# A change to a kernel

A Trainium2 kernel in raw Bass. Each change is traced through the code before it is run; then its result is given, and at the end why.

## The inputs

The reference program's inputs, by name, type and shape:

~~~text
x: float32 [64, 128, 256]
adj: int32 [64, 128, 128]
L0_gnn_ln1_g: float32 [256]
L0_gnn_ln1_b: float32 [256]
L0_gnn_ln2_g: float32 [256]
L0_gnn_ln2_b: float32 [256]
L0_gnn_wq: float32 [256, 256]
L0_gnn_bq: float32 [256]
L0_gnn_wk: float32 [256, 256]
L0_gnn_bk: float32 [256]
L0_gnn_wv: float32 [256, 256]
L0_gnn_bv: float32 [256]
L0_gnn_wo: float32 [256, 256]
L0_gnn_bo: float32 [256]
L0_gnn_w1: float32 [256, 1024]
L0_gnn_b1: float32 [1024]
L0_gnn_w2: float32 [1024, 256]
L0_gnn_b2: float32 [256]
L1_gnn_Wq: float32 [256, 256]
L1_gnn_Wk: float32 [256, 256]
L1_gnn_Wv: float32 [256, 256]
L1_gnn_Wo: float32 [256, 256]
L1_gnn_bo: float32 [256]
L1_gnn_gamma: float32 [256]
L1_gnn_beta: float32 [256]
~~~

## The kernel

This version passes the check below. Parts that the changes do not touch are left out, as marked.

~~~python
import concourse.bass as bass
from concourse import mybir
from contextlib import ExitStack
GRAPHS, NODES, D = 64, 128, 256
HEADS = 8
HD = D // HEADS
HIDDEN = 4 * D
PER = 4
GROUPS = GRAPHS // PER + 1
TOK = PER * NODES
KT = D // 128
HT = HIDDEN // 128
HPT = 128 // HD
# ... lines 14 to 21 left out
def size(g):
    return 2 if isinstance(g, int) and g in (0, GROUPS - 1) else PER
def pairs(g):
    return range(size(g) // 2)
def graph0(g):
    return 0 if isinstance(g, int) and g == 0 else PER * g - 2
def pair0(g):
    return 0 if isinstance(g, int) and g == 0 else 2 * g - 1
def ln0(g):
    return 0 if isinstance(g, int) and g == 0 else 13 * g - 6
def ln_end(g):
    return ln0(g) + 3 * size(g) + 1
def is_last(g):
    return isinstance(g, int) and g == GROUPS - 1
# ... lines 36 to 39 left out
def build(nc, x, adj, ln1_g, ln1_b, ln2_g, ln2_b, wq, bq, wk, bk, wv, bv, wo, bo, w1, b1, w2, b2,
# ... lines 41 to 49 left out
    with ExitStack() as ctx:
        def sb(name, shape, dt=f32):
            return ctx.enter_context(nc.sbuf_tensor(name, shape, dt))
        def sem(name):
            return ctx.enter_context(nc.semaphore(name))
# ... lines 55 to 88 left out
        p_s = sb("p_s", [128, HPT, 4, NODES])
        neg_max = sb("neg_max", [128, HPT, 4])
        psum = sb("psum", [128, HPT, 4])
        rsum = sb("rsum", [128, HPT, 4])
# ... lines 93 to 98 left out
        x2 = sb("x2", [128, PER, D])
# ... lines 100 to 102 left out
        vo = sb("vo", [128, PER, D])
        p1 = sb("p1", [128, PER, NODES])
# ... lines 105 to 114 left out
        def by_blocks(g):
            return not (isinstance(g, int) and g < 2)
# ... lines 117 to 119 left out
        def blocks_done(g, q, r):
            return 4 * (pair0(g) - pair0(2) + q) + r + 1
# ... lines 122 to 134 left out
        l1_T = {"wq1": x1_b2[:, 0:KT, :], "wk1": x1_b2[:, KT:2 * KT, :], "wv1": x2[:, KT:2 * KT, :]}
        bv_cols = x1[:, KT, :].rearrange("p (t n) -> p t n", t=KT)
        lns = {n: dict(stats=sb(f"stats{n}", [128, PER, 6]), mv=sb(f"mv{n}", [128, PER, 2]),
                       ve=sb(f"ve{n}", [128, PER]), rstd=sb(f"rstd{n}", [128, PER])) for n in (1, 2, 3, 4)}
        def ln_of(n, g):
            return lns[4 if n == 3 and is_last(g) else n]
# ... lines 141 to 147 stand in the diff
                            t=(7, 4), s1=5, vo=(6,), p1=7, av1=(6,)),
                       dict(nx=(4, 7), k=(5, 6), q=(5, 4), v=(6, 4), av=(0, 2), wo=(1, 3)),
                       dict(nx=(7, 5), k=(5, 6), q=(5, 6)))
        l1_bank, l1_mm_bank = (4, 6, 5), (7, 4)
        def at(n, g):
            if isinstance(g, int) and g < len(first_banks):
# ... lines 154 to 180 left out
        pe_s, pe_pT, pe_av, pe_wo = sem("pe_s"), sem("pe_pT"), sem("pe_av"), sem("pe_wo")
        pe_n2T = sem("pe_n2T")
        pe_up, pe_down = sem("pe_up"), sem("pe_down")
# ... lines 184 to 187 left out
        act_k, act_q, act_v = sem("act_k"), sem("act_q"), sem("act_v")
        act_p, act_pT = sem("act_p"), sem("act_pT")
        act_attn, act_wo, dve_wo = sem("act_attn"), sem("act_wo"), sem("dve_wo")
        act_n2T = sem("act_n2T")
        act_h, act_h_hi = sem("act_h"), sem("act_h_hi")
        act_x2T, act_x2T_hi = sem("act_x2T"), sem("act_x2T_hi")
        act_t, act_vo = sem("act_t"), sem("act_vo")
        act_p1, act_p1T = sem("act_p1"), sem("act_p1T")
# ... lines 196 to 201 stand in the diff
        dve_n2T = sem("dve_n2T")
        dve_h = sem("dve_h")
        dve_x2 = sem("dve_x2")
        dve_x2T = sem("dve_x2T")
        dve_t, dve_vo = sem("dve_t"), sem("dve_vo")
        dve_s1, dve_r1 = sem("dve_s1"), sem("dve_r1")
# ... lines 208 to 222 left out
        def _(sp):
            def load_x(g):
                if not (isinstance(g, int) and g <= 1):
                    sp.wait_ge(ln_dve[1], ln0(g))
                    sp.wait_ge(pool_xbo, g)
                sp.dma_start(xs[:, 0:size(g), :], group_of(x, "n d", g)).then_inc(x_load, 16)
            def load_adj(g):
                sp.wait_ge(pool_bias, g)
                sp.dma_start(adj_i[:, 0:size(g), :], group_of(adj, "n k", g)).then_inc(adj_load, 16)
# ... lines 232 to 236 left out
            def store_blocks(g, q):
                sp.wait_ge(dve_blocks, blocks_done(g, q, HPT - 1))
                for a in range(NODES // 32):
                    sp.dma_start(parked[q].rearrange("r b j a x -> j (r b) a x")[:, :, a, :],
                                 pT[32 * a:32 * a + 32, :, :, :].rearrange("p r b x -> p (r b) x")).then_inc(park_store[q], 16)
            def load_blocks(g, q):
                for u in pairs(g):
                    sp.wait_ge(park_store[u], 64 * g - 64)
                sp.dma_start(pT_of[q][:, :, :, :].rearrange("p r a x -> p r (a x)"),
                             parked[q].rearrange("r b j a x -> (b j) r (a x)")).then_inc(park_load[q], 16)
            def load_row(dst, src, signal):
                sp.dma_start(dst[:, :], src.rearrange("(a d) -> a d", a=1).to_broadcast([128, D])).then_inc(signal, 16)
# ... lines 249 to 262 left out
            load_adj(1)
            for i in range(2):
                load_weight("w2", w2_raw[i], w2[HIDDEN // 2 * i:HIDDEN // 2 * (i + 1)])
            for dst, src in row_loads:
# ... lines 267 to 291 stand in the diff
                sp.dma_start(out[graph0(GROUPS - 2) + 2 * q:graph0(GROUPS - 2) + 2 * q + 2].rearrange("b n d -> n b d"),
                             y[:, of_pair(q), :]).then_inc(out_store, 16)
            for b in range(2):
                sp.wait_ge(dve_out, PER + b + 1)
                sp.dma_start(out[GRAPHS - 2 + b], home("y", GROUPS - 1)[:, b, :]).then_inc(out_store, 16)
            sp.wait_ge(out_store, 16 * (GROUPS + 2))
        @block.tensor
        def _(pe):
# ... lines 300 to 352 left out
            def l1_transpose(i):
                pe.wait_ge(w_load["l1"], L1_ALL)
                pe.wait_ge(*((dve_nxT, 4), (act_k, 4), (dve_h, 4))[i])
# ... lines 356 to 372 left out
                    last.then_inc(pe_l1_mm, 1)
            def norm_transpose(g):
                if isinstance(g, int) and g == 2:
# ... lines 376 to 382 stand in the diff
                    last.then_inc(pe_nxT, 1)
            def project_k(g, m):
                if isinstance(g, int) and g <= 2:
# ... lines 386 to 406 left out
            def project_v(g, q):
                if q == 0:
                    pe.wait_ge(dve_nxT, 2 * g + 2)
                if isinstance(g, int) and g == 1:
                    pe.wait_ge(*((act_l1, 2), (dve_h, 3))[q])
                elif isinstance(g, int) and g == 2 and q == 1:
                    pe.wait_ge(act_p1T, 1)
                elif not (isinstance(g, int) and g < 3):
                    pe.wait_ge(*((dve_x1, pair0(g) - 1), (dve_vo, g - 2))[q])
                for b in (2 * q, 2 * q + 1):
                    for t in range(KT):
                        last = mm3(bank[at("v", g)[q]][:, row(b)], both(nxT, ALL, t, nodes(b)), both(wv_p, ALL, t),
                                   t == 0, t == KT - 1)
                last.then_inc(pe_v, 1)
            def scores(g, q):
                if q == 0:
                    pe.wait_ge(act_k, 2 * g + 2)
# ... lines 424 to 430 stand in the diff
                    pe.wait_ge(dve_x1, pair0(g))
                else:
                    pe.wait_ge(act_pT, 2 * pair0(g) + 2)
                    pe.wait_ge(dve_pT, 2 * pair0(g) + 2)
                for place in range(4):
                    b, t = 2 * q + place // 2, place % 2
                    for r in range(HPT):
                        part = slice(HD * r, HD * r + HD)
# ... lines 439 to 441 left out
            def p_transpose(g, q):
                for r in range(HPT):
                    pe.wait_ge(dve_p, 4 * (pair0(g) + q) + r + 1)
                    for place in range(4):
                        last = tr(bank[r][:, nodes(place)], p_s[:, r, place, :], ident[:, :])
                    last.then_inc(pe_pT, 1)
            def attend(g, q):
                if by_blocks(g):
                    pe.wait_ge(park_load[q], 16 * g - 16)
                else:
                    pe.wait_ge(act_pT, 2 * (pair0(g) + q) + 2)
                    pe.wait_ge(dve_pT, 2 * (pair0(g) + q) + 2)
                pe.wait_ge(act_v, pair0(g) + q + 1)
                for place in range(4):
                    b, t = 2 * q + place // 2, place % 2
                    for r in range(HPT):
                        last = mm(bank[at("av", g)[q]][HD * r:HD * r + HD, nodes(place)], v[:, b, HPT * t + r, :],
                                  pT_part(g, q, r, place), start=True, stop=True, tile_position=(0, HD * r))
                last.then_inc(pe_av, 1)
            def out_project(g, q):
                if isinstance(g, int) and g == 0:
                    pe.wait_ge(dve_wo, 1)
                pe.wait_ge(dve_attn, pair0(g) + q + 1)
                for b in range(2):
                    for t in range(KT):
                        last = mm3(bank[at("wo", g)[q]][:, row(b)], both(avT_of[q], ALL, 2 * b + t), both(wo_p, ALL, t),
                                   t == 0, t == KT - 1)
                last.then_inc(pe_wo, 1)
            def n2_transpose(g, B):
# ... lines 471 to 478 stand in the diff
                        last = tr(bank[at("n2", g)[t]][:, nodes(b)], nx[:, b, 128 * t:128 * t + 128], ident[:, :])
                    last.then_inc(pe_n2T, 1)
            def mlp_up(g, j, A):
                if j == 0:
                    pe.wait_ge(dve_n2T, 2 * g + 2)
                if is_last(g):
                    if j >= 4:
                        pe.wait_ge(dve_h, HT * g + j - 3)
# ... lines 487 to 491 left out
                elif j == 2:
                    pe.wait_ge(dve_y, graph0(g) - 2 if not isinstance(g, int) or g > 1 else graph0(g))
# ... lines 494 to 497 left out
                elif j >= 4:
                    pe.wait_ge(dve_h, HT * g + j - 3)
# ... lines 500 to 503 left out
            def mlp_down(g, q, graphs=(0, 1)):
                if q == 0 and graphs[0] == 0:
                    pe.wait_ge(dve_h, HT * g + (7 if isinstance(g, int) and g == 0 else 5))
                for b in [2 * q + i for i in graphs]:
                    for i in range(HT):
                        j = hidden(g, i)
                        if b == 0:
                            pe.wait_ge(dve_h, HT * g + i + 1)
                        last = mm3(bank[at("down", g)[q]][:, row(b)], both(hT, ALL, j, nodes(b)), both(w2_p, ALL, j),
                                   i == 0, i == HT - 1)
                if graphs[-1] == 1:
                    last.then_inc(pe_down, 1)
            def last_down(g, b, tiles):
                if b == 0 and tiles[0] == 0:
                    pe.wait_ge(dve_h, HT * g + 5)
                for j in tiles:
                    if b == 0:
                        pe.wait_ge(dve_h, HT * g + j + 1)
# ... lines 522 to 525 left out
            def x2_transpose(g):
                pe.wait_ge(dve_x2, pair0(g) + (size(g) if is_last(g) else size(g) // 2))
                if isinstance(g, int) and g == 0:
                    pe.wait_ge(dve_lo, SPLIT["vo1"])
                for t in range(KT):
                    for b in range(size(g)):
                        last = tr(bank[at("x2", g)[t]][:, nodes(b)], home("x2", g)[:, b, 128 * t:128 * t + 128], ident[:, :])
# ... lines 533 to 547 stand in the diff
                    for t in range(KT):
                        last = mm(bank[at("s1", g)][:, nodes(b)], home("tT", g)[:, t, nodes(b)], home("x2T_f", g)[:, t, nodes(b)],
                                  start=(t == 0), stop=(t == KT - 1))
                last.then_inc(pe_s1, 1)
            def vo_project(g, q, P):
                if isinstance(g, int) and g == 0:
# ... lines 554 to 561 stand in the diff
                                   t == 0, t == KT - 1)
                last.then_inc(pe_vo, 1)
            def p1_transpose(g):
                pe.wait_ge(act_p1, graph0(g) + size(g))
                if isinstance(g, int) and g == GROUPS - 2:
# ... lines 567 to 587 left out
            def turn(gp, ga, gb):
# ... lines 589 to 592 left out
                mlp_up(gb, 7, True)
                project_k(gp, 0)
# ... lines 595 to 614 stand in the diff
                if size(gp) > 2:
                    project_v(gp, 1)
# ... lines 617 to 622 left out
            def first_turn():
# ... lines 624 to 631 left out
                pe.wait_ge(dve_x1, 2)
# ... lines 633 to 648 left out
                out_project(1, 1)
                project_q(2, 1)
# ... lines 651 to 663 stand in the diff
                mlp_up(gb, 4, True)
                attend(ga, 0)
                mlp_up(gb, 5, True)
                mlp_up(gb, 6, True)
                out_project(ga, 0)
# ... lines 669 to 671 left out
                mlp_down(gb, 1)
                for j in range(4):
                    mlp_up(ga, j, False)
                x2_transpose(gb)
                for j in range(4, HT):
# ... lines 677 to 683 stand in the diff
                last_down(ga, 1, range(2, HT))
                pe.wait_ge(dve_vo, gb)
                attend1(gb, 0)
                x2_transpose(ga)
                vo_project(gb, 1, False)
# ... lines 689 to 695 stand in the diff
                attend1(ga, 0)
            pe.wait_ge(pool_ident, 2)
# ... lines 698 to 739 left out
        def _(act):
            run = nc.scalar.activation
# ... lines 742 to 760 left out
            def layer1_high(k):
                w, scale = ((qk1_p, SCALE1), (vo1_p, 1.0))[k]
                act.wait_ge(pe_l1_mm, 1 + k)
                run(w[0][:, :, :], bank[l1_mm_bank[k]][:, :].rearrange("p (m d) -> p m d", m=KT), ACT.Copy,
                    scale=scale).then_inc(act_hi, 1)
            def l1_copy(i, n):
                act.wait_ge(pe_l1, 1 + i)
                run(l1_T[n], bank[l1_bank[i]][:, :].rearrange("p (c d) -> p c d", c=KT), ACT.Identity).then_inc(act_l1, 1)
# ... lines 769 to 772 left out
            def k_copy(g, t):
# ... lines 774 to 778 left out
                run(kT[:, t, toks(g)], bank[at("k", g)[t]][:, toks(g)], ACT.Identity, bias=cols["bk"][:, t:t + 1]).then_inc(act_k, 1)
            def q_copy(g, t):
                act.wait_ge(pe_q, 2 * g + t + 1)
                run(qT[:, t, toks(g)], bank[at("q", g)[t]][:, toks(g)], ACT.Identity, bias=cols["bq"][:, t:t + 1]).then_inc(act_q, 1)
            def v_copy(g, q):
                act.wait_ge(pe_v, pair0(g) + q + 1)
                act.wait_ge(pe_av, pair0(g) - 1 if q == 0 and not (isinstance(g, int) and g < 2) else pair0(g))
                identity(v[:, of_pair(q), :, :],
# ... lines 787 to 794 stand in the diff
                act.wait_ge(pe_pT, 4 * (pair0(g) + q) + r + 1)
                run(pT_of[q][:, r, :, :], bank[r][:, :].rearrange("p (h n) -> p h n", h=4), ACT.Identity).then_inc(act_pT, 1)
            def high_wo():
                act.wait_ge(w_load["wo"], 16)
                run(wo_p[0][:, :, :], raw["wo"], ACT.Copy).then_inc(act_wo, 1)
            def attn_high(g, q):
                act.wait_ge(pe_av, pair0(g) + q + 1)
                act.wait_ge(pe_wo, pair0(g))
                identity(avT_of[q][0], bank[at("av", g)[q]][:, :].rearrange("p (h n) -> p h n", h=4)).then_inc(act_attn, 1)
            def n2T_copy(g):
                for t in range(KT):
                    act.wait_ge(pe_n2T, 2 * g + t + 1)
                    identity(n2T[0][:, t, toks(g)], bank[at("n2", g)[t]][:, toks(g)]).then_inc(act_n2T, 1)
            def gelu(g, i):
                j = hidden(g, i)
                if isinstance(g, int) and g == 0:
                    act.wait_ge(pe_up, 2 * (j // 2) + 2)
                    if j % 2:
                        act.wait_ge(dve_h, i - 1)
                else:
                    act.wait_ge(pe_up, HT * g + j + 1)
                h = up_place(g, j)
                run(h, h, ACT.Gelu, bias=cols["b1"][:, j:j + 1]).then_inc(act_h, 1)
                act.wait_ge(act_h, HT * g + i + 1)
                act.wait_ge(pe_down, pair0(g))
                identity(hT[0][:, j, toks(g)], h).then_inc(act_h_hi, 1)
            def x2T_copy(g):
                for t in range(KT):
                    act.wait_ge(pe_x2T, 2 * g + t + 1)
                    identity(home("x2T_f", g)[:, t, toks(g)], bank[at("x2", g)[t]][:, toks(g)]).then_inc(act_x2T, 1)
# ... lines 825 to 828 left out
            def last_x2T(g):
                for t in range(KT):
                    act.wait_ge(pe_x2T, 2 * g + t + 1)
                    identity(home("x2T", g)[0][:, t, toks(g)], bank[at("x2", g)[t]][:, toks(g)]).then_inc(act_x2T_hi, 1)
                for t in range(KT):
                    act.wait_ge(dve_x2T, 2 * g + t + 1)
                    identity(home("x2T_f", g)[:, t, toks(g)], bank[at("x2", g)[t]][:, toks(g)]).then_inc(act_x2T, 1)
            def t_copy(g):
                act.wait_ge(pe_t, 2 * g + 1)
                run(home("tT", g)[:, 0, toks(g)], bank[at("t", g)[0]][:, toks(g)], ACT.Identity).then_inc(act_t, 1)
            def exps1(g):
                act.wait_ge(dve_s1, g + 1)
# ... lines 841 to 845 left out
            def vo_copy(g, q=0):
                act.wait_ge(pe_vo, pair0(g) + q + 1)
                run(home("vo", g)[:, of_pair(q), :], bank[at("vo", g)[q]][:, :].rearrange("p (b d) -> p b d", b=2), ACT.Identity).then_inc(act_vo, 1)
# ... lines 849 to 852 left out
            def turn(gp, ga, gb):
                whole = size(gp) > 2
# ... lines 855 to 858 left out
                for j in range(5, HT):
                    gelu(gb, j)
                k_copy(gp, 0)
                k_copy(gp, 1)
                run(probe[:, :], minus_half[:, 0:1], ACT.Exp)
# ... lines 864 to 887 stand in the diff
                    v_copy(gp, 1)
            def first_turn():
                run(probe[:, :], minus_half[:, 0:1], ACT.Gelu)
# ... lines 891 to 914 left out
                q_copy(2, 1)
                t_copy(0)
# ... lines 917 to 930 stand in the diff
                gelu(gb, 1)
                for j in range(2, 5):
                    gelu(gb, j)
                attn_high(ga, 0)
                for j in range(5, HT):
# ... lines 936 to 998 left out
        def _(dve):
            V = nc.vector
# ... lines 1001 to 1045 left out
            def l1_low(k, n, w, scale):
                dve.wait_ge(act_hi, SPLIT[n])
                low(w[1][:, :, :], bank[l1_mm_bank[k]][:, :].rearrange("p (m d) -> p m d", m=KT), w[0][:, :, :],
                    scale).then_inc(dve_lo, 1)
            def sums(n, g, src, graphs):
                for b in graphs:
                    V.bn_stats(ln_of(n, g)["stats"][:, b, :], src[:, b, :]).then_inc(ln_dve[n], 1)
            def moments(n, g):
# ... lines 1054 to 1056 left out
                for b in range(k):
                    V.bn_aggr(t["mv"][:, b, :], t["stats"][:, b, :]).then_inc(s, 1)
                dve.wait_ge(s, ln0(g) + 2 * k)
                dve.wait_ge(ln_pool[n], g)
                V.tensor_scalar(t["ve"][:, 0:k], t["mv"][:, 0:k, 1], EPS, None, ALU.add).then_inc(s, 1)
            def normed(n, g, src, dst):
# ... lines 1063 to 1065 left out
                for b in range(size(g)):
                    V.tensor_scalar(dst[:, b, :], src[:, b, :], t["mv"][:, b, 0:1], t["rstd"][:, b:b + 1],
                                    ALU.subtract, ALU.mult).then_inc(s, 1)
# ... lines 1069 to 1076 left out
            def norm1(g):
                if not (isinstance(g, int) and g < 2):
                    dve.wait_ge(pe_n2T, 2 * g - 2)
                normed(1, g, x_of(g), nx)
            def nxT_low(g):
                for t in range(KT):
                    dve.wait_ge(act_nxT, 2 * g + t + 1)
                    low(nxT[1][:, t, toks(g)], bank[at("nx", g)[t]][:, toks(g)], nxT[0][:, t, toks(g)]).then_inc(dve_nxT, 1)
            def biased(g, q, r):
# ... lines 1086 to 1109 stand in the diff
                    else:
                        dve.wait_ge(park_store[0], 64 * g - 64)
                V.transpose(pT[:, r, :, :].rearrange("p b (l i) -> p l b i", l=4),
                            p_s[:, r, :, :].rearrange("p l (b j) -> p l b j", j=32)).then_inc(dve_blocks, 1)
            def pT_copy(g, q, r):
                dve.wait_ge(pe_pT, 4 * (pair0(g) + q) + r + 1)
                V.tensor_copy(pT_of[q][:, r, :, :], bank[r][:, :].rearrange("p (h n) -> p h n", h=4)).then_inc(dve_pT, 1)
# ... lines 1117 to 1119 left out
            def attn_low(g, q):
                dve.wait_ge(act_attn, pair0(g) + q + 1)
                low(avT_of[q][1], bank[at("av", g)[q]][:, :].rearrange("p (h n) -> p h n", h=4),
                    avT_of[q][0]).then_inc(dve_attn, 1)
            def residual1(g, q, B):
# ... lines 1125 to 1129 left out
                V.tensor_tensor(x1[:, of_pair(q), :], bank[at("wo", g)[q]][:, :].rearrange("p (b d) -> p b d", b=2),
                                x_bo[:, of_pair(q), :], ALU.add).then_inc(dve_x1, 1)
            def sums2(g, q):
                dve.wait_ge(dve_x1, pair0(g) + q + 1)
# ... lines 1134 to 1137 left out
            def n2T_low(g):
                for t in range(KT):
                    dve.wait_ge(act_n2T, 2 * g + t + 1)
                    low(n2T[1][:, t, toks(g)], bank[at("n2", g)[t]][:, toks(g)], n2T[0][:, t, toks(g)]).then_inc(dve_n2T, 1)
            def h_low(g, i):
                j = hidden(g, i)
                dve.wait_ge(act_h_hi, HT * g + i + 1)
                low(hT[1][:, j, toks(g)], up_place(g, j), hT[0][:, j, toks(g)]).then_inc(dve_h, 1)
# ... lines 1146 to 1149 left out
                V.tensor_tensor(home("x2", g)[:, b, :], bank[at("down", g)[b]][:, 0:D], x1_b2[:, b, :], ALU.add).then_inc(dve_x2, 1)
            def residual2(g, q):
                dve.wait_ge(pe_down, pair0(g) + q + 1)
                if q == 0:
                    dve.wait_ge(pool_x1b, g + 1)
                    dve.wait_ge(dve_y, graph0(g))
                V.tensor_tensor(home("x2", g)[:, of_pair(q), :], bank[at("down", g)[q]][:, :].rearrange("p (b d) -> p b d", b=2),
                                x1_b2[:, of_pair(q), :], ALU.add).then_inc(dve_x2, 1)
            def x2T_low(g):
                for t in range(KT):
                    dve.wait_ge(act_x2T_hi, 2 * g + t + 1)
                    x_p = home("x2T", g)
                    low(x_p[1][:, t, toks(g)], bank[at("x2", g)[t]][:, toks(g)], x_p[0][:, t, toks(g)]).then_inc(dve_x2T, 1)
# ... lines 1163 to 1170 left out
                    last = V.tensor_tensor_reduce(home("p1", g)[:, b, :], bank[at("s1", g)][:, NODES * b:NODES * b + NODES],
                                                  pen1[:, b, :], -1.0, -3.0 * MASKED, ALU.add, ALU.min, neg_max1[:, b:b + 1])
                last.then_inc(dve_s1, 1)
            def vo_copy(g, q=1):
                dve.wait_ge(pe_vo, pair0(g) + q + 1)
                V.tensor_copy(vo[:, of_pair(q), :], bank[at("vo", g)[q]][:, :].rearrange("p (b d) -> p b d", b=2)).then_inc(dve_vo, 1)
# ... lines 1177 to 1179 left out
            def residual3(g, q):
# ... lines 1181 to 1187 left out
                for b in (2 * q, 2 * q + 1):
                    if is_last(g):
                        dve.wait_ge(pe_av1, pair0(g) + b + 1)
                    V.scalar_tensor_tensor(out=home("y", g)[:, b, :], in0=av1_place(g, b),
                                           scalar=rsum1[:, b:b + 1], in1=home("x2", g)[:, b, :],
                                           op0=ALU.mult, op1=ALU.add).then_inc(dve_y, 1)
# ... lines 1194 to 1199 left out
            def end_sums(u):
# ... lines 1201 to 1203 left out
                for b in (2 * q, 2 * q + 1):
                    V.bn_stats(ln_of(3, g)["stats"][:, b, :], home("y", g)[:, b, :]).then_inc(end_dve, 1)
            def end_moments(u):
# ... lines 1207 to 1209 left out
                dve.wait_ge(ln_pool[3], GROUPS - 2)
                dve.sem_inc(stand_dve, 1)
                for b in (2 * q, 2 * q + 1):
                    V.bn_aggr(t["mv"][:, b, :], t["stats"][:, b, :]).then_inc(end_dve, 1)
                dve.wait_ge(end_dve, 7 * u + 4)
                V.tensor_scalar(t["ve"][:, of_pair(q)], t["mv"][:, of_pair(q), 1], EPS, None, ALU.add).then_inc(end_dve, 1)
            def end_gained(u):
# ... lines 1217 to 1219 left out
                for b in (2 * q, 2 * q + 1):
                    V.scalar_tensor_tensor(out=o[:, b, :], in0=o[:, b, :], scalar=t["mv"][:, b, 0:1], in1=rows["gamma"][:, :],
                                           op0=ALU.subtract, op1=ALU.mult).then_inc(end_dve, 1)
            def end_shifted(u):
# ... lines 1224 to 1227 left out
                for b in (2 * q, 2 * q + 1):
                    V.scalar_tensor_tensor(out=o[:, b, :], in0=o[:, b, :], scalar=t["rstd"][:, b:b + 1], in1=rows["beta"][:, :],
                                           op0=ALU.mult, op1=ALU.add).then_inc(dve_out, 1)
            def turn(gp, ga, gb, gc):
                whole = size(gp) > 2
# ... lines 1233 to 1294 stand in the diff
                divided(1, 0, 2)
                l1_low(0, "qk1", qk1_p, SCALE1)
                divided(1, 0, 3)
# ... lines 1298 to 1330 left out
                biased(2, 0, 0)
                biased(2, 0, 1)
                norm2(1)
                biased1(0)
                biased(2, 0, 2)
                biased(2, 0, 3)
# ... lines 1337 to 1349 stand in the diff
                h_low(gb, 0)
                moments(3, gc)
                h_low(gb, 1)
                h_low(gb, 2)
                attn_low(ga, 0)
# ... lines 1355 to 1449 left out
        def _(pool):
            P = nc.gpsimd
# ... lines 1452 to 1457 left out
            def rstd(n, g):
                k = size(g)
                pool.wait_ge(ln_dve[n], ln0(g) + 2 * k + 1)
                t = ln_of(n, g)
                P.tensor_tensor(t["rstd"][:, 0:k], t["ve"][:, 0:k], minus_half[:, 0:k], ALU.pow).then_inc(ln_pool[n], 1)
# ... lines 1463 to 1466 left out
                P.tensor_tensor(t["rstd"][:, of_pair(q)], t["ve"][:, of_pair(q)], minus_half[:, of_pair(q)], ALU.pow).then_inc(end_pool, 1)
            def adjacency(g):
                k = size(g)
                pool.wait_ge(adj_load, 16 * g + 16)
                pool.wait_ge(pool_adj_f, g)
                pool.sem_inc(stand_pool, 1)
                P.tensor_copy(adj_g[:, 0:k, :], adj_i[:, 0:k, :]).then_inc(pool_adj, 1)
                pool.wait_ge(pool_adj, g + 1)
                pool.sem_inc(stand_pool, 1)
                P.tensor_scalar(pen0[:, 0:k, :], adj_g[:, 0:k, :], 0.0, MASKED, ALU.is_le, ALU.mult).then_inc(pool_pen0, 1)
            def edges(g):
                k = size(g)
                pool.wait_ge(pool_adj, g + 1)
                pool.wait_ge(pool_bias, g)
                pool.sem_inc(stand_pool, 1)
                P.tensor_scalar(adj_s[:, 0:k, :], adj_g[:, 0:k, :], 0.1, None, ALU.mult).then_inc(pool_edge, 1)
                pool.wait_ge(pool_edge, 2 * g + 1)
                P.tensor_tensor(adj_s[:, 0:k, :], adj_s[:, 0:k, :], adj_g[:, 0:k, :], ALU.mult).then_inc(pool_edge, 1)
            def bias(g):
                k = size(g)
                pool.wait_ge(dve_s, 4 * pair0(g))
                pool.wait_ge(pool_pen0, g + 1)
                pool.wait_ge(pool_edge, 2 * g + 2)
                P.tensor_tensor(bias0[:, 0:k, :], adj_s[:, 0:k, :], pen0[:, 0:k, :], ALU.add).then_inc(pool_bias, 1)
            def mask1(g):
                k = size(g)
                pool.wait_ge(dve_s1, g)
                pool.wait_ge(pool_adj_f, g + 1)
                pool.sem_inc(stand_pool, 1)
                P.tensor_scalar(pen1[:, 0:k, :], adj_f[:, 0:k, :], 0.0, MASKED, ALU.is_equal, ALU.mult).then_inc(pool_pen1, 1)
            def move_up(g):
                k = size(g)
                pool.wait_ge(pool_adj, g + 1)
                pool.wait_ge(pool_pen1, g)
                pool.sem_inc(stand_pool, 1)
                P.tensor_copy(adj_f[:, 0:k, :], adj_g[:, 0:k, :]).then_inc(pool_adj_f, 1)
            def first_x_plus_bo():
                pool.wait_ge(ln_dve[1], ln_end(0))
                pool.wait_ge(dve_shift, 7)
                P.tensor_tensor(x_bo[:, 0:2, :], x_bo[:, 0:2, :], row_of("bo", 2), ALU.add).then_inc(pool_xbo, 1)
            def x_plus_bo(g):
                k = size(g)
                pool.wait_ge(x_load, 16 * g)
                pool.wait_ge(dve_x1, pair0(g))
                P.tensor_tensor(x_bo[:, 0:k, :], xs[:, 0:k, :], row_of("bo", k), ALU.add).then_inc(pool_xbo, 1)
            def x1_plus_b2(g):
                k = size(g)
                pool.wait_ge(dve_x1, pair0(g) + k // 2)
                if isinstance(g, int) and g == 0:
                    pool.wait_ge(row_load, ROWS_ALL)
                    pool.wait_ge(pe_l1_mm, 1)
                else:
                    pool.wait_ge(dve_x2, pair0(g))
                P.tensor_tensor(x1_b2[:, 0:k, :], x1[:, 0:k, :], row_of("b2", k), ALU.add).then_inc(pool_x1b, 1)
            def x2_plus_bo(g):
                k = size(g)
                pool.wait_ge(pe_x2T, 2 * g + 2)
                x = home("x2", g)
                P.tensor_tensor(x[:, 0:k, :], x[:, 0:k, :], row_of("bo1", k), ALU.add).then_inc(pool_x2b, 1)
            def gain(g, graphs):
                pool.wait_ge(ln_dve[3], ln_end(g) - size(g) + graphs)
                o = home("y", g)
                P.tensor_tensor(o[:, 0:graphs, :], o[:, 0:graphs, :], row_of("gamma", graphs), ALU.mult).then_inc(pool_out, 1)
            def offset(g, graphs):
# ... lines 1531 to 1551 stand in the diff
            def last_turn(ga, gb, gc):
                rstd(3, gc)
                pool.wait_ge(ln_dve[3], ln_end(gc))
                gain(gc, size(gc))
                offset(gc, size(gc))
                rstd(2, ga)
                pool.wait_ge(ln_dve[2], ln_end(ga))
# ... lines 1559 to 1570 left out
            pool.wait_ge(ln_dve[1], ln_end(1))
            first_x_plus_bo()
            adjacency(1)
            edges(1)
            bias(1)
            rstd(2, 0)
            pool.wait_ge(ln_dve[2], ln_end(0))
            x_plus_bo(1)
# ... lines 1579 to 1585 stand in the diff
            turn(GROUPS - 1, GROUPS - 2, GROUPS - 3, GROUPS - 4)
            last_turn(GROUPS - 1, GROUPS - 2, GROUPS - 3)
# ... lines 1588 to 1606 left out
~~~

## The check

Each version is built for the chip and then run in the instruction-level simulator with its race detector on. The run must end, and the outputs must be finite and agree with the reference within bounds. A version can fail by a data race, a semaphore race, a deadlock, NaN or inf, wrong values, a read of memory that it has not written, or a refusal by the build. The simulator fills memory that was never written with NaN and refuses most reads of bytes that still belong to an earlier tile.

## Change 1, to the kernel above

~~~diff
--- before.py
+++ after.py
@@ -141,7 +141,7 @@
         bank = [ctx.enter_context(nc.psum_tensor(f"bank{i}", [128, 512], f32)) for i in range(8)]
         up_bank = (4, 5, 6, 7)
         usual_banks = dict(nx=(0, 1), k=(2, 3), q=(0, 1), v=(6, 7), av=(6, 7), wo=(6, 7), up=up_bank, down=(4, 5),
-                           n2=(4, 5), x2=(4, 5), t=(4, 5), s1=7, vo=(6, 7), p1=6, av1=(6, 7))
+                           n2=(4, 5), x2=(4, 5), t=(4, 5), s1=5, vo=(6, 7), p1=6, av1=(6, 7))
         own_banks = dict(nx=(0, 1), k=(2, 3), q=(0, 1), v=(6,), av=(0,), wo=(1,), up=(0, 1, 2, 3), down=(0, 1),
                          n2=(2, 3), x2=(2, 3), t=(4, 5), s1=1, vo=(0,), p1=3, av1=(2, 1))
         first_banks = (dict(nx=(6, 7), k=(5, 6), q=(5, 4), v=(6,), av=(0,), wo=(1,), n2=(4, 5), down=(6,), x2=(7, 4),
@@ -196,6 +196,7 @@
         ln_dve = {n: sem(f"ln{n}_dve") for n in (1, 2, 3)}
         dve_nxT = sem("dve_nxT")
         dve_s, dve_r, dve_p = sem("dve_s"), sem("dve_r"), sem("dve_p")
+        pool_p = sem("pool_p")
         dve_blocks = sem("dve_blocks")
         park_store, park_load = [sem(f"park_store{q}") for q in range(2)], [sem(f"park_load{q}") for q in range(2)]
         dve_pT, dve_attn, dve_x1 = sem("dve_pT"), sem("dve_attn"), sem("dve_x1")
@@ -267,25 +268,27 @@
                 load_row(dst, src, row_load)
             load_adj(2)
             load_x(2)
+            load_adj(3)
             store_blocks(2, 0)
-            load_adj(3)
             load_x(3)
-            def turn(gp, ga, gc):
-                store_blocks(ga, 1)
-                load_blocks(ga, 0)
-                load_blocks(ga, 1)
+            store_blocks(2, 1)
+            for q in range(2):
+                load_blocks(2, q)
+            def turn(gp, gc):
                 if not is_last(gp):
                     load_adj(gp + 1)
                 store(gc)
                 store_blocks(gp, 0)
                 if not is_last(gp):
                     load_x(gp + 1)
-            turn(3, 2, 0)
+                    store_blocks(gp, 1)
+                for q in pairs(gp):
+                    load_blocks(gp, q)
+            turn(3, 0)
             with sp.Fori(3, GROUPS - 3) as g:
-                turn(g + 1, g, g - 2)
-            turn(GROUPS - 2, GROUPS - 3, GROUPS - 5)
-            turn(GROUPS - 1, GROUPS - 2, GROUPS - 4)
-            load_blocks(GROUPS - 1, 0)
+                turn(g + 1, g - 2)
+            turn(GROUPS - 2, GROUPS - 5)
+            turn(GROUPS - 1, GROUPS - 4)
             store(GROUPS - 3)
             for q in range(2):
                 sp.wait_ge(dve_out, 2 * q + 2)
@@ -376,7 +379,7 @@
                     pe.wait_ge(dve_l1, 1)
                 pe.wait_ge(ln_dve[1], ln_end(g))
                 if not (isinstance(g, int) and g < 3):
-                    pe.wait_ge(dve_p, 4 * pair0(g))
+                    pe.wait_ge(act_p, 4 * pair0(g))
                 for t in range(KT):
                     for b in range(size(g)):
                         last = tr(bank[at("nx", g)[t]][:, nodes(b)], nx[:, b, 128 * t:128 * t + 128], ident[:, :])
@@ -424,7 +427,7 @@
                     pe.wait_ge(act_q, 2 * g + 2)
                 if by_blocks(g):
                     if q == 1:
-                        pe.wait_ge(dve_p, 4 * pair0(g) + 4)
+                        pe.wait_ge(act_p, 4 * pair0(g) + 4)
                     elif isinstance(g, int) and g == 2:
                         pe.wait_ge(dve_x1, pair0(g))
                 elif q == 0:
@@ -471,8 +474,7 @@
                 if B:
                     pe.wait_ge(act_t, g)
                     pe.wait_ge(dve_t, g)
-                    if isinstance(g, int) and g == 1:
-                        pe.wait_ge(dve_s1, g)
+                    pe.wait_ge(dve_s1, g)
                 pe.wait_ge(ln_dve[2], ln_end(g))
                 for t in range(KT):
                     for b in range(size(g)):
@@ -533,15 +535,15 @@
                     last.then_inc(pe_x2T, 1)
             def t_project(g):
                 pe.wait_ge(dve_x2T, 2 * g + 2)
+                if is_last(g):
+                    pe.wait_ge(dve_s1, g)
                 for m in range(KT):
                     for t in range(KT):
                         last = mm3(bank[at("t", g)[m]][:, toks(g)], both(qk1_p, ALL, t, nodes(m)),
                                    both(home("x2T", g), ALL, t, toks(g)),
                                    t == 0, t == KT - 1)
                     last.then_inc(pe_t, 1)
-            def scores1(g, A):
-                if A:
-                    pe.wait_ge(dve_x1, pair0(g + 1) + size(g + 1) // 2)
+            def scores1(g):
                 pe.wait_ge(act_t, g + 1)
                 pe.wait_ge(dve_t, g + 1)
                 for b in range(size(g)):
@@ -554,8 +556,8 @@
                     pe.wait_ge(dve_lo, SPLIT["vo1"])
                 if P and q == 0:
                     pe.wait_ge(act_v, pair0(g + 2) + 1)
-                if q == 1:
-                    pe.wait_ge(dve_s1, g + 1)
+                if P and q == 1:
+                    pe.wait_ge(dve_x1, pair0(g + 1) + size(g + 1) // 2)
                 for b in (2 * q, 2 * q + 1):
                     for t in range(KT):
                         last = mm3(bank[at("vo", g)[q]][:, row(b)], both(home("x2T", g), ALL, t, nodes(b)), both(vo1_p, ALL, t),
@@ -595,20 +597,21 @@
                 project_k(gp, 1)
                 project_q(gp, 0)
                 project_q(gp, 1)
-                mlp_down(gb, 0)
-                scores(gp, 0)
                 attend(ga, 0)
                 attend(ga, 1)
-                mlp_down(gb, 1)
+                scores(gp, 0)
+                mlp_down(gb, 0)
+                mlp_down(gb, 1, (0,))
                 if size(gp) > 2:
                     scores(gp, 1)
+                mlp_down(gb, 1, (1,))
+                out_project(ga, 0)
                 x2_transpose(gb)
-                out_project(ga, 0)
                 out_project(ga, 1)
+                project_v(gp, 0)
                 t_project(gb)
-                project_v(gp, 0)
-                scores1(gb, True)
                 vo_project(gb, 0, True)
+                scores1(gb)
                 vo_project(gb, 1, True)
                 n2_transpose(ga, True)
                 p1_transpose(gb)
@@ -651,13 +654,13 @@
                 t_project(0)
                 scores(2, 0)
                 pe.wait_ge(act_q, 6)
-                scores1(0, False)
+                scores1(0)
                 vo_project(0, 0, False)
                 n2_transpose(1, True)
                 p1_transpose(0)
+                scores(2, 1)
                 project_v(2, 1)
                 attend1_pairs(0)
-                scores(2, 1)
             def last_turn(ga, gb):
                 for j in range(4):
                     mlp_up(gb, j, True)
@@ -677,7 +680,7 @@
                     mlp_up(ga, j, False)
                 t_project(gb)
                 vo_project(gb, 0, False)
-                scores1(gb, False)
+                scores1(gb)
                 last_down(ga, 0, range(0, HT))
                 last_down(ga, 1, range(0, 2))
                 p1_transpose(gb)
@@ -689,7 +692,7 @@
                 t_project(ga)
                 pe.wait_ge(act_vo, gb + 1)
                 attend1(gb, 1)
-                scores1(ga, False)
+                scores1(ga)
                 vo_project(ga, 0, False)
                 p1_transpose(ga)
                 pe.wait_ge(act_vo, ga + 1)
@@ -787,8 +790,15 @@
                          bank[at("v", g)[q]][:, :].rearrange("p (b h d) -> p b h d", b=2, h=HEADS)).then_inc(act_v, 1)
             def exps(g, q, r):
                 act.wait_ge(dve_s, 4 * (pair0(g) + q) + r + 1)
+                if by_blocks(g):
+                    if q == 1:
+                        act.wait_ge(dve_blocks, blocks_done(g, 0, r))
+                    elif r == 0:
+                        act.wait_ge(pe_av, pair0(g))
                 for place in range(4):
-                    last = run(bank[r][:, NODES * place:NODES * place + NODES], p_s[:, r, place, :], ACT.Exp, scale=-1.0,
+                    scored, part = bank[r][:, NODES * place:NODES * place + NODES], p_s[:, r, place, :]
+                    to, of = (part, scored) if by_blocks(g) else (scored, part)
+                    last = run(to, of, ACT.Exp, scale=-1.0,
                                bias=neg_max[:, r, place:place + 1], accum_out=psum[:, r, place:place + 1])
                 last.then_inc(act_p, 1)
             def pT_copy(g, q, r):
@@ -864,24 +874,21 @@
                 q_copy(gp, 0)
                 q_copy(gp, 1)
                 attn_high(ga, 0)
-                exps(gp, 0, 0)
-                exps(gp, 0, 1)
-                exps(gp, 0, 2)
-                exps(gp, 0, 3)
                 attn_high(ga, 1)
+                for r in range(HPT):
+                    exps(gp, 0, r)
+                if whole:
+                    exps(gp, 1, 0)
+                    exps(gp, 1, 1)
+                    exps(gp, 1, 2)
                 x2T_copy(gb)
                 x2T_high(gb)
                 if whole:
-                    exps(gp, 1, 0)
-                    exps(gp, 1, 1)
+                    exps(gp, 1, 3)
+                v_copy(gp, 0)
                 t_copy(gb)
-                if whole:
-                    exps(gp, 1, 2)
-                v_copy(gp, 0)
-                if whole:
-                    exps(gp, 1, 3)
+                vo_copy(gb)
                 exps1(gb)
-                vo_copy(gb)
                 n2T_copy(ga)
                 p1T_copy(gb)
                 if whole:
@@ -917,14 +924,16 @@
                 exps(2, 0, 0)
                 exps(2, 0, 1)
                 exps1(0)
+                exps(2, 0, 2)
+                exps(2, 0, 3)
                 vo_copy(0)
                 n2T_copy(1)
-                exps(2, 0, 2)
                 p1T_copy(0)
+                exps(2, 1, 0)
+                exps(2, 1, 1)
                 v_copy(2, 1)
-                exps(2, 0, 3)
-                for r in range(HPT):
-                    exps(2, 1, r)
+                exps(2, 1, 2)
+                exps(2, 1, 3)
             def last_turn(ga, gb):
                 run(probe[:, :], minus_half[:, 0:1], ACT.Gelu)
                 gelu(gb, 0)
@@ -1086,24 +1095,26 @@
                 dve.wait_ge(pe_s, pair0(g) + q + 1)
                 if q == 0 and r == 0:
                     dve.wait_ge(pool_bias, g + 1)
-                    dve.wait_ge(pe_av, pair0(g))
-                if q == 1 and by_blocks(g):
-                    dve.wait_ge(dve_blocks, blocks_done(g, 0, r))
+                    if not by_blocks(g):
+                        dve.wait_ge(pe_av, pair0(g))
                 dve.sem_inc(stand_dve, 1)
                 for place in range(4):
+                    scored = bank[r][:, NODES * place:NODES * place + NODES]
                     last = V.tensor_tensor_reduce(
-                        p_s[:, r, place, :], bank[r][:, NODES * place:NODES * place + NODES],
+                        scored if by_blocks(g) else p_s[:, r, place, :], scored,
                         bias0[:, 2 * q + place // 2, :], -1.0, -3.0 * MASKED, ALU.add, ALU.min, neg_max[:, r, place:place + 1])
                 last.then_inc(dve_s, 1)
+            def inverse(g, q, r):
+                dve.wait_ge(act_p, 4 * (pair0(g) + q) + r + 1)
+                V.reciprocal(rsum[:, r, :], psum[:, r, :]).then_inc(dve_r, 1)
             def divided(g, q, r):
                 count = 4 * (pair0(g) + q) + r + 1
-                dve.wait_ge(act_p, count)
-                V.reciprocal(rsum[:, r, :], psum[:, r, :]).then_inc(dve_r, 1)
+                inverse(g, q, r)
                 dve.wait_ge(dve_r, count)
                 V.tensor_tensor(p_s[:, r, :, :], bank[r][:, :].rearrange("p (h n) -> p h n", h=4),
                                 rsum[:, r, :, None].to_broadcast([128, 4, NODES]), ALU.mult).then_inc(dve_p, 1)
             def blocks(g, q, r):
-                dve.wait_ge(dve_p, 4 * (pair0(g) + q) + r + 1)
+                dve.wait_ge(pool_p, blocks_done(g, q, r))
                 if r == 0:
                     if q == 0:
                         dve.wait_ge(pe_av, pair0(g) - 1)
@@ -1233,62 +1244,60 @@
                 sums1(gp)
                 moments(1, gp)
                 h_low(gb, 0)
+                norm1(gp)
+                for j in range(1, 5):
+                    h_low(gb, j)
                 sums3(gc)
-                norm1(gp)
-                h_low(gb, 1)
-                h_low(gb, 2)
+                nxT_low(gp)
                 moments(3, gc)
-                h_low(gb, 3)
+                h_low(gb, 5)
+                h_low(gb, 6)
+                h_low(gb, 7)
                 norm3(gc)
-                h_low(gb, 4)
-                nxT_low(gp)
-                for j in range(5, HT):
-                    h_low(gb, j)
+                attn_low(ga, 0)
+                attn_low(ga, 1)
                 for r in range(HPT):
                     biased(gp, 0, r)
-                attn_low(ga, 0)
-                divided(gp, 0, 0)
+                inverse(gp, 0, 0)
+                inverse(gp, 0, 1)
+                inverse(gp, 0, 2)
                 blocks(gp, 0, 0)
-                divided(gp, 0, 1)
+                inverse(gp, 0, 3)
+                residual2(gb, 0)
                 blocks(gp, 0, 1)
-                residual2(gb, 0)
-                divided(gp, 0, 2)
-                divided(gp, 0, 3)
-                attn_low(ga, 1)
                 blocks(gp, 0, 2)
-                residual2(gb, 1)
                 blocks(gp, 0, 3)
                 if whole:
                     biased(gp, 1, 0)
                     biased(gp, 1, 1)
-                x2T_low(gb)
+                    biased(gp, 1, 2)
+                residual2(gb, 1)
+                if whole:
+                    biased(gp, 1, 3)
+                    inverse(gp, 1, 0)
+                    inverse(gp, 1, 1)
                 residual1(ga, 0, True)
                 if whole:
-                    biased(gp, 1, 2)
+                    inverse(gp, 1, 2)
+                    blocks(gp, 1, 0)
+                x2T_low(gb)
                 residual1(ga, 1, True)
                 if whole:
-                    biased(gp, 1, 3)
+                    inverse(gp, 1, 3)
+                    blocks(gp, 1, 1)
                 sums2(ga, 0)
                 sums2(ga, 1)
+                if whole:
+                    blocks(gp, 1, 2)
                 moments(2, ga)
                 t_copy(gb)
                 if whole:
-                    divided(gp, 1, 0)
-                    blocks(gp, 1, 0)
+                    blocks(gp, 1, 3)
                 norm2(ga)
                 biased1(gb)
-                if whole:
-                    divided(gp, 1, 1)
-                    blocks(gp, 1, 1)
                 vo_copy(gb)
-                if whole:
-                    divided(gp, 1, 2)
-                    blocks(gp, 1, 2)
                 n2T_low(ga)
                 inverse_sums1(gb)
-                if whole:
-                    divided(gp, 1, 3)
-                    blocks(gp, 1, 3)
                 residual3(gb, 0)
                 residual3(gb, 1)
             def first_turn():
@@ -1337,13 +1346,17 @@
                 n2T_low(1)
                 inverse_sums1(0)
                 for r in range(HPT):
-                    divided(2, 0, r)
-                    blocks(2, 0, r)
+                    inverse(2, 0, r)
+                blocks(2, 0, 0)
+                blocks(2, 0, 1)
+                for r in range(HPT):
+                    biased(2, 1, r)
+                blocks(2, 0, 2)
+                blocks(2, 0, 3)
                 residual3(0, 0)
                 for r in range(HPT):
-                    biased(2, 1, r)
+                    inverse(2, 1, r)
                 for r in range(HPT):
-                    divided(2, 1, r)
                     blocks(2, 1, r)
             def last_turn(ga, gb, gc):
                 sums3(gc)
@@ -1531,21 +1544,42 @@
                 pool.wait_ge(pool_out, 2 * g + 1)
                 o = home("y", g)
                 P.tensor_tensor(o[:, 0:graphs, :], o[:, 0:graphs, :], row_of("beta", graphs), ALU.add).then_inc(pool_out, 1)
+            def normal(g, q, r):
+                pool.wait_ge(dve_r, 4 * (pair0(g) + q) + r + 1)
+                P.tensor_tensor(p_s[:, r, :, :], p_s[:, r, :, :], rsum[:, r, :, None].to_broadcast([128, 4, NODES]),
+                                ALU.mult).then_inc(pool_p, 1)
+            def first_turn():
+                rstd(1, 2)
+                pool.wait_ge(ln_dve[1], ln_end(2))
+                adjacency(2)
+                edges(2)
+                bias(2)
+                x2_plus_bo(0)
+                rstd(2, 1)
+                pool.wait_ge(ln_dve[2], ln_end(1))
+                x_plus_bo(2)
+                for r in range(HPT):
+                    normal(2, 0, r)
+                for r in range(HPT):
+                    normal(2, 1, r)
+                x1_plus_b2(1)
+                mask1(1)
+                move_up(2)
             def turn(gp, ga, gb, gc):
                 rstd(1, gp)
                 pool.wait_ge(ln_dve[1], ln_end(gp))
-                if gc is not None:
-                    rstd(3, gc)
                 adjacency(gp)
                 edges(gp)
                 bias(gp)
-                if gc is not None:
-                    gain(gc, size(gc))
-                    offset(gc, size(gc))
-                x2_plus_bo(gb)
+                rstd(3, gc)
+                gain(gc, size(gc))
+                offset(gc, size(gc))
+                for q in pairs(gp):
+                    for r in range(HPT):
+                        normal(gp, q, r)
                 x_plus_bo(gp)
                 rstd(2, ga)
-                pool.wait_ge(ln_dve[2], ln_end(ga))
+                x2_plus_bo(gb)
                 x1_plus_b2(ga)
                 mask1(ga)
                 move_up(gp)
@@ -1579,7 +1613,7 @@
             mask1(0)
             move_up(1)
             x1_plus_b2(0)
-            turn(2, 1, 0, None)
+            first_turn()
             turn(3, 2, 1, 0)
             with pool.Fori(3, GROUPS - 2) as g:
                 turn(g + 1, g, g - 1, g - 2)
~~~

### Trace

1. Hunks in order.
 - Bank table: usual `s1` moves from bank 7 to bank 5.
 - Semaphores: new `pool_p`.
 - SP: `load_blocks(gp, q)` moves into the turn that stores group gp; `load_adj(3)` moves earlier.
 - PE waits: `norm_transpose` and `scores` q=1 change from `dve_p` to `act_p`; `n2_transpose` always waits `dve_s1`; `t_project` gains `dve_s1` for the last group; `scores1` loses its `dve_x1` wait; `vo_project` q=1 trades `dve_s1` for `dve_x1`.
 - PE turn: `attend(ga, 0)` and `attend(ga, 1)` now stand before `scores(gp, 0)` and both `mlp_down` calls; `mlp_down(gb, 1)` is split; `project_v` and `scores1` move. `first_turn` moves `scores(2, 1)`.
 - ACT: `exps` reads the bank and writes `p_s` for blocked groups, with new waits; the order changes.
 - DVE: `biased` works in place in the bank; `inverse` is split from `divided`; `blocks` waits `pool_p`; the order changes.
 - Pool: `normal` multiplies `p_s` by `rsum`; separate `first_turn`; the turn is reordered.

2. Does the new `p_s` path have its orders? Take g=3: `pair0(3)` = 5. `exps(3,0,0)` waits `pe_av` 5, so group 2's attends are done, hence its `park_load`, `park_store` and `blocks`: old `p_s` is free. `exps(3,1,r)` waits `blocks_done(3,0,r)`. With `pair0(2)` = 3 that is 4*2 + r + 1 = 9 + r, and DVE issues group 2's eight blocks first. Closed.

3. `psum`, `rsum` and `neg_max` hold one pair at a time. `inverse(3,1,r)` waits `act_p` 24 + r + 1. That exp waited for `blocks(3,0,r)`, which waited `pool_p`, the end of `normal(3,0,r)`; so `rsum[r]` is free. `psum[r]` was read before that same `normal`. `biased(3,1,r)` rewrites `neg_max[r]` after `pe_s`, and those scores waited `act_p` 24, the end of all four first exps. All three hold.

4. Is the new operand placement legal? `tensor_tensor_reduce` has one PSUM input and `bias0` in SBUF, with f32 output into PSUM, inside the access table of the Trainium skill's page "PSUM — Partial Sum Buffer". `normal` on Pool touches only SBUF `p_s` and `rsum`. `scored` and `rsum` have writers before their reads.

5. Banks 0 to 3: `norm_transpose(3)` waits `act_p` 20, the last exp of group 2, now the last reader there. `scores(3,1)` waits `act_p` 24. No later DVE read of the bank exists for blocked groups, since `divided` is gone from them.

6. `s1` in bank 5: `scores1(gb)` waits `act_t` and `dve_t` gb+1, so t in banks 4 and 5 is copied. The next writer, `n2_transpose(ga, True)`, waits `dve_s1` ga = gb+1, so `biased1(gb)` has finished. The last group's `t_project` waits `dve_s1` g. `vo_project(gb,1)` on bank 7 now needs only residual1's read, and gets `dve_x1` pair0(ga)+2. Nothing open here.

7. Could SP and Pool deadlock? In turn 3, `load_x(4)` waits `pool_xbo` 4, from `x_plus_bo(3)` after all normals of group 3. Those need `exps(3,1,3)`, which needs `blocks(3,0,3)`; `blocks(3,1,0)` needs `park_store[0]`, issued by `store_blocks(3,0)` before `load_x(4)`. No cycle. `rstd(2, ga)` follows the normals, and DVE has issued `inverse(gp,1,3)` before `norm2(ga)`. The last group has only pair 0, so skipping `store_blocks(gp,1)` agrees with `pairs(gp)`. `load_blocks(3)` overwrites `pT_of` only after group 3's stores, which follow `pe_av` 5.

8. Does PE wait on something DVE or ACT reaches later? `attn_low(ga, 0/1)` precede `biased(gp,...)`, matching attends before scores. `residual2(gb,0)` needs `mlp_down(gb,0)`; `biased(gp,1,r)` needs `scores(gp,1)`, before the last half of `mlp_down(gb,1)`. `residual1(ga,0)` precedes `x2T_low(gb)`, and PE issues `out_project(ga,0)` before `x2_transpose(gb)`. The orders agree.

9. The moved attends: who owned banks 6 and 7? Usual `up_bank = (4, 5, 6, 7)` and `av=(6, 7)`. An up tile is 4*128 f32 = 2 KiB, a whole bank, so eight tiles use four banks twice. `mlp_up` with `j >= 4` waits `dve_h` HT*g+j-3, the low part of tile j-4; tile 6 therefore follows tile 2 in bank 6, and tile 7 follows tile 3 in bank 7. ACT runs `run(h, h, ACT.Gelu...)` in place there, then `identity(hT[0]...)` reads it; DVE `h_low` reads it and increments `dve_h`.

10. Which wait stood between those reads and `attend`? Before, `mlp_down(gb, 0)` came first, and its b=0 loop waits `dve_h` HT*g+i+1 for i to 7, so all eight tiles were read. `scores(gp, 0)` also came first, and waits `act_k`, which follows the gelus on ACT. Both now come after the attends.

11. Does `attend` itself cover it? Its waits for a blocked group are `park_load[q]` 16*g-16 and `act_v`. In turn (4,3,2), ga=3: `park_load[0]` 32 is issued by SP in turn(3, 0), the previous turn; `act_v` 6 comes from the previous turn's `v_copy`. Neither depends on this turn's `gelu(2, 6)` or `h_low(2, 6)`.

12. Can an earlier PE wait cover it? `mlp_up(gb, 7)` waits only four `dve_h` increments of this group. If the projections wait for `nxT_low(gp)`, DVE issues that after `h_low(gb, 4)` and before `h_low(gb, 5)`, `h_low(gb, 6)` and `h_low(gb, 7)`. That order yields at most five tiles. The bodies of `project_k` and `project_q` are partly left out; their usual banks 0 to 3 give no need for a `dve_h` wait of 7 or 8. `mlp_down` spells out `dve_h` +5 for bank 4, the kind of wait the moved attends lack for 6 and 7.

13. Consequence: `attend(ga,0)` may write bank 6 while ACT or DVE still works on up tile 6, and `attend(ga,1)` bank 7 against tile 7. The same PSUM page makes two engines on one bank and quadrant an error, and the attends write all four quadrants. The first full turn (3,2,1) already has it: group 2 takes usual `av`, group 1 usual `up`.

14. Remaining places: in `first_turn`, `exps(2,0,3)` precedes `scores(2,1)`'s need of `act_p` 16, and `blocks(2,0,0)` precedes `biased(2,1,0)`; no cycle. The split `mlp_down` writes bank 5 only, and the scores between its halves use banks 0 to 3.

15. Weighing: the softmax rewiring is ordered throughout. The unordered bank 6 and 7 writes remain, resting on printed waits, with the projection bodies unseen. A conflict there should be reported before any wrong value. The forecast is a data race in the first full turn.

Verdict before the run: it fails with a data race (chance of passing: 27 in 100).

### Result

The version failed with a data race.

~~~text
PsumBankConflict: PSUM bank conflict (core 0): PE WRITE(bank6) and the earlier Activation READ(bank6) both use PSUM bank 6, partitions 0-31, and nothing orders them: the earlier instruction is Activation instruction #180 and engine PE is only synchronized with Activation instructions through #176.
Prior Instruction I-2941 : ACT Activation wait:S[pe_down]>=1 out=[dt.float32r@hT_hi_set+3072:[[4096, 128], [1, 512]]] in=[dt.float32@bank6_set:[[512, 128], [1, 512]], 0, 1, 0] func=ActivationFunctionType.Identity  update:S[act_h_hi]++1
Current Instruction I-1039 :  PE Matmult wait:S[act_v]>=4 out=[dt.float32@bank6_set:[[512, 32], [1, 128]]] in=[dt.float32@pT_set:[[2048, 128], [128, 4], [1, 32]], dt.float32@v_set:[[1024, 128], [1, 32]]] start_tensor_calc=True stop_tensor_calc=True tile_size=(128, 32) tile_position=(0, 0) 
~~~

## Trying a fix

Steps 9 to 13 found it. The PE matmult waiting `act_v` 4 is `attend(2, 0)`; Activation #180, offset 3072 = 6*512, reads group 1's up tile 6, past #176. PE needs `dve_h` `HT * gb + HT` before `attend(ga, 0)`, covering bank 7 too.

~~~diff
--- before.py
+++ after.py
@@ -598,4 +598,5 @@
                 project_q(gp, 0)
                 project_q(gp, 1)
+                pe.wait_ge(dve_h, HT * gb + HT)
                 attend(ga, 0)
                 attend(ga, 1)
~~~

The eighth `dve_h` increment of group gb follows all its `h_low` reads, and each of those follows its tile's gelu and `identity`, so banks 6 and 7 are free. DVE issues `h_low(gb, 7)` before `attn_low(ga, 0)`, and PE has issued `mlp_up(gb, 7)`, so no cycle appears. The main risk is a later race among the moved `project_v`, `vo_project` and `scores1` calls, or in left-out lines, that this fault hid. Chance of passing: 77 in 100.

The patched version passed the check.

The run confirms that the `dve_h` wait orders both attends after every `h_low` of group gb. It is a cure, though not run on a chip. It asks slightly more than needed: `attend(ga, 0)` writes only bank 6 but also waits for tile 7. The new PE order stays. `last_turn` needs no such wait, since `own_banks` puts the last group's `av` in bank 0; the lines of `at` that pick it are left out. The other hunks were not tested alone.

## Why change 1 failed

The deciding rule is from the Trainium skill's PSUM page: engines are kept apart by bank and quadrant, so a matmul may not write a quadrant of a bank while another engine accesses it, and one that overwrites a tile has to follow the tile's last read. `mlp_down(gb, 0)`, whose b=0 loop waits `dve_h` up to HT*g+8, stood before the attends and protected them.

A chip could be harmed if the two accesses overlap: that page says they collide, raising an error, and colliding reads return wrong data (not run).

The trace in hindsight. The forecast was right, and by the real cause. Steps 9 to 11 decided it, and step 13 named the turn and the groups that the message confirms.

Step 12 rested partly on the left-out bodies of `project_k` and `project_q`. The message settles that doubt for tile 6: no earlier PE wait reached Activation #180. The tile 7 conflict in bank 7 and the DVE reads are likely; the message names neither. The patched version waits for both tiles. It keeps the softmax and `s1` changes and passed, so the simulator found no fault in what steps 2 to 8 accept. Step 1 is too broad in places: `n2_transpose` waits `dve_s1` only with `B`, `vo_project` gets its `dve_x1` wait only with `P`, and `biased` works in the bank only for blocked groups.

To carry over. When an instruction is moved ahead of others on its engine's queue, list the waits of the instructions it now precedes and check which of them freed the memory it writes, here a PSUM bank; its own waits may cover only its inputs.
